# A change to a kernel

A Trainium2 kernel in raw Bass. Each change is traced through the code before it is run; then its result is given, and at the end why.

## The inputs

The reference program's inputs, by name, type and shape:

~~~text
x: float32 [32, 128, 128]
cond_1024: float32 [32, 128]
ctx_1024: float32 [32, 77, 128]
L0_xcond_W_mod: float32 [128, 768]
L0_xcond_b_mod: float32 [768]
L0_xcond_W_qkv: float32 [128, 384]
L0_xcond_b_qkv: float32 [384]
L0_xcond_W_proj: float32 [128, 128]
L0_xcond_b_proj: float32 [128]
L0_xcond_W_qc: float32 [128, 128]
L0_xcond_b_qc: float32 [128]
L0_xcond_W_kvc: float32 [128, 256]
L0_xcond_b_kvc: float32 [256]
L0_xcond_W_cproj: float32 [128, 128]
L0_xcond_b_cproj: float32 [128]
L0_xcond_W_mlp1: float32 [128, 512]
L0_xcond_b_mlp1: float32 [512]
L0_xcond_W_mlp2: float32 [512, 128]
L0_xcond_b_mlp2: float32 [128]
~~~

## The kernel

This version passes the check below. Parts that the changes do not touch are left out, as marked.

~~~python
from contextlib import ExitStack
import concourse.bass as bass
from concourse import mybir
B, T, C = 32, 128, 128
H, D = 16, 8
S = 77
F = 512
G = 2
NPAIR = B // G
GT, GS = G * T, G * S
NF = F // 128
MG = 4
NGRP = B // MG
NU = 8
TICKS = 2 * NU
EPS = 1e-6
SCALE = float(D) ** -0.5
COMBOS = [(0, 0), (0, 1), (0, 2), (1, 0), (1, 1), (2, 0)]
NCMB = len(COMBOS)
ZROW = D * NCMB
MROW = 126
def self_max(t):
    return ("here", t) if t < NU else None
def self_exp(t):
    return ("here", t - NU) if t >= NU else None
def self_pv(t):
    return ("here", t - NU - 1) if t > NU else ("back1", NU - 1) if t == 0 else None
def cross_max(t):
    return ("back2", t - NU) if t >= NU else None
def cross_exp(t):
    return ("back3", t) if t < NU else None
def cross_pv(t):
    return ("back3", t - 1) if 1 <= t <= NU else None
def ring(*streams):
    return [(n, *f(t)) for t in range(TICKS) for n, f in streams if f(t)]
MAX_RING = ring(("self", self_max), ("cross", cross_max))
EXP_RING = ring(("self", self_exp), ("cross", cross_exp))
MISC = [("max_c1", "back3", 0), ("o_t", "back1", 1), ("ctx_t", "back1", 0), ("x_t", "ahead", 0),
        ("ob_t", "back1", 1), ("max_s0", "here", 0), ("qk", "ahead", 1), ("proj", "back1", 0), ("v", "ahead", 1),
        ("y_t", "back1", 0), ("max_s1", "here", 1), ("oc_t", "back3", 1), ("kv_c", "back1", 0), ("obc_t", "back3", 1),
        ("max_c0", "back2", 0), ("x1_t", "back1", 1), ("proj_c", "back3", 0), ("q_c", "back1", 1)]
BANK = {name: bank for name, _, bank in MISC}
class Pair:
    def __init__(self, i, k):
        self.i, self.k = i, k
        self.n = 2 * i + k
        self.par = k % 2
        self.turn = i + k // 2
    def exists(self):
        return not isinstance(self.n, int) or 0 <= self.n < NPAIR
    def first(self, m=1):
        return isinstance(self.n, int) and self.n < m
    def shift(self, d):
        return Pair(self.i, self.k + d)
class Slot:
    def __init__(self, i, k):
        here = Pair(i, k)
        self.pairs = {"far": here.shift(2), "ahead": here.shift(1), "here": here,
                      "back1": here.shift(-1), "back2": here.shift(-2), "back3": here.shift(-3)}
        self.i, self.k = i, k
    def pair(self, whose):
        p = self.pairs[whose]
        return p if p.exists() else None
    def unit(self, use):
        return (self.pair(use[0]), use[1]) if use and self.pair(use[0]) else None
    def last(self, n=0):
        return isinstance(self.i, int) and 2 * self.i + self.k == LAST_SLOT - n
    def before(self):
        return Slot(self.i, self.k - 1)
    def bank_before(self, uses, stream, u):
        at = next(n for n, (name, _, unit) in enumerate(uses) if (name, unit) == (stream, u))
        bank, slot = at % 2, self
        for _ in range(3 * len(uses)):
            at -= 2
            if at < 0:
                slot, at = slot.before(), at + len(uses)
            name, whose, unit = uses[at]
            if slot.pairs[whose].exists():
                return bank, (name, slot.pairs[whose], unit)
        return bank, None
    def job_before(self, name):
        names = [m[0] for m in MISC]
        slot, at = self, names.index(name)
        for _ in range(4 * len(MISC)):
            at -= 1
            if at < 0:
                slot, at = slot.before(), len(MISC) - 1
            job, whose, bank = MISC[at]
            if bank == BANK[name] and slot.pairs[whose].exists():
                return job, slot.pairs[whose]
        return None
FIRST_SLOT, LAST_SLOT = -2, NPAIR + 2
LOOP = (2, (NPAIR - 2) // 2)
def slots(engine, emit):
    for s in range(FIRST_SLOT, 2 * LOOP[0]):
        emit(Slot(s // 2, s % 2))
    with engine.Fori(LOOP[0], LOOP[1]) as i:
        emit(Slot(i, 0))
        emit(Slot(i, 1))
    for s in range(2 * LOOP[1], LAST_SLOT + 1):
        emit(Slot(s // 2, s % 2))
def block_kernel(nc, x, cond, ctx, w_mod, b_mod, w_qkv, b_qkv, w_proj, b_proj, w_qc, b_qc, w_kvc, b_kvc,
                 w_cproj, b_cproj, w_mlp1, b_mlp1, w_mlp2, b_mlp2, out):
    f32, bf16 = mybir.dt.float32, mybir.dt.bfloat16
    ALU, ACT, AX = mybir.AluOpType, mybir.ActivationFunctionType, mybir.AxisListType
    es = ExitStack()
    with es:
        def sb(name, shape, dt=f32):
            return es.enter_context(nc.sbuf_tensor(name, shape, dt))
        def pairbuf(name, shape, dt=f32):
            return [sb(f"{name}{i}", shape, dt) for i in range(2)]
        sems = {}
        def sem(name):
            sems[name] = es.enter_context(nc.semaphore(name))
            return sems[name]
# ... lines 116 to 127 left out
        bmod_sb = sb("bmod_sb", [C, 6])
        bdh = sb("bdh", [C, 4])
        bv_sb = sb("bv_sb", [C, 2])
        bo_sb = sb("bo_sb", [C, 3])
# ... lines 132 to 142 left out
        mhalf = sb("mhalf", [128, MG])
        qk_st = pairbuf("qk_st", [128, H, 2, GT], bf16)
        qkc_st = pairbuf("qkc_st", [128, H, 2, GT], bf16)
        v_m = pairbuf("v_m", [T, G, H, 32])
        vc_m = pairbuf("vc_m", [T, G, H, 32])
        ln = {}
        for kind, rows in (("x", T), ("ctx", S), ("x1", T)):
            ln[kind] = dict(rows=rows, stats=sb(f"{kind}_stats", [rows, G, 6]), mv=sb(f"{kind}_mv", [rows, G, 2]),
                            ve=sb(f"{kind}_ve", [rows, G]), rstd=sb(f"{kind}_rstd", [rows, G]),
                            xn=sb(f"{kind}_n", [rows, G, C]))
        xmT = sb("xmT", [C, GT])
        cT = sb("cT", [C, GS])
        x1T = sb("x1T", [C, GT])
        qkp = sb("qkp", [C, 2, 3, GT], bf16)
        qkcp = sb("qkcp", [C, 2, 3, GT], bf16)
        qkr = sb("qkr", [C, 2, GT])
        qcx = sb("qcx", [C, GT])
        kcx = sb("kcx", [C, GS])
        qcr = sb("qcr", [C, GT])
        kcr = sb("kcr", [C, GS])
        mx = sb("mx", [T, G, H])
        mxc = sb("mxc", [T, G, H])
        nm = sb("nm", [T, G, 2, H], bf16)
        nmc = sb("nmc", [T, G, 2, H], bf16)
        nmT = sb("nmT", [2 * H, G, T], bf16)
        nmcT = sb("nmcT", [2 * H, G, T], bf16)
        p_s = [sb(f"p_s{i}", [T, 4, T]) for i in range(2)]
        p_c = [sb(f"p_c{i}", [T, 4, T]) for i in range(2)]
        att = {}
        for kind in ("s", "c"):
            att[kind] = dict(sum=sb(f"{kind}_sum", [128, G, 2, T]),
                             rden=sb(f"{kind}_rden", [T, 2 * G, 8]),
                             o=sb(f"{kind}_o", [T, 2 * G, 8, D]))
        oT = sb("oT", [C, GT])
        ocT = sb("ocT", [C, GT])
        yT = sb("yT", [C, GT])
        bc3 = sb("bc3", [C, 3], bf16)
        bcr = sb("bcr", [C, 1])
# ... lines 181 to 192 left out
        ps = [es.enter_context(nc.psum_tensor(f"ps{i}", [128, 512], f32)) for i in range(8)]
        ps_max, ps_st, ps_o, ps_oc, ps_misc = ps[0:2], ps[2:4], ps[4], ps[5], ps[6:8]
        ps_nt, ps_h, ps_y, ps_yt = ps[4], ps[0:4], ps[5], ps[7]
        for name in ("w_in wm_in wq_in bm_in bd_in b_in x_in0 x_in1 x_in2 x_in3 c_in0 c_in1 c_in2 c_in3 z_pool z_dve zq_set zk_set zv_set zvc_set zs1_in zc0_in zc1_in "
                     "pad_set id_set wdh_set cond_t condT_set "
                     "tanh_set sig_set silu_set mod_ps mod_set bo_ps bo_set gb_set bc1_set bcr_set bc2_set bc3_set bc_ps bc_set "
                     "xt_ps qk_ps v_ps ctxt_ps kvc_ps proj_ps yt_ps x1t_ps qc_ps projc_ps mts_ps mtc_ps "
                     "smax_ps smaxc_ps st_ps stc_ps pv_ps pvc_ps ot_ps obt_ps oct_ps obct_ps "
                     "xmT_set qk0_set v_set cT_set kvc0_set y_set x1T_set qc0_set exp_set expc_set "
                     "sum_set sumc_set oT_set ocT_set "
                     "qkr_set kcr_set qcr_set mx_set mxc_set nmh_set nm_set nmch_set nmc_set nmT_set "
                     "nmcT_set rden_set o_set rdenc_set oc_set x1_set x2_set "
                     "qk1_set qk2_set kc1_set kc2_set qc1_set qc2_set "
                     "qk_in0 qk_in1 qkc_in0 qkc_in1 m_in0 m_in1 mc_in0 mc_in1 "
                     "m_stats_set m_mv_set m_ve_set m_rstd_set m_n_set m_nt_ps m_nT_set m_h_ps m_hT_set m_y_ps "
                     "m_y_set m_yt_ps m_out_set out0 out1").split():
            sem(name)
        for name in ("SP", "Pool", "DVE"):
            sem(f"held_{name}")
        for kind in ln:
            for what in ("stats", "mv", "ve", "rstd", "n"):
                sem(f"{kind}_{what}_set")
        def w(eng, name, value):
            eng.wait_ge(sems[name], value)
        def hold(eng, name, value):
            eng.wait_ge(sems[name], value)
            eng.sem_inc(sems[f"held_{eng.engine.name}"], 1)
        EMPTIED = {"proj": ("y_set", lambda p: p.n + 1), "max_c1": ("nmcT_set", lambda p: 2 * p.n + 2),
                   "y_t": ("x1_set", lambda p: p.n + 1), "ctx_t": ("cT_set", lambda p: p.n + 1),
                   "kv_c": ("kvc0_set", lambda p: p.n + 1), "x1_t": ("x1T_set", lambda p: p.n + 1),
                   "max_s0": ("nmT_set", lambda p: 2 * p.n + 1), "q_c": ("qc0_set", lambda p: p.n + 1),
                   "x_t": ("xmT_set", lambda p: p.n + 1), "qk": ("qkr_set", lambda p: p.n + 1),
                   "max_s1": ("nmT_set", lambda p: 2 * p.n + 2), "proj_c": ("x2_set", lambda p: p.n + 1),
                   "v": ("v_set", lambda p: p.n + 1),
                   "max_c0": ("nmcT_set", lambda p: 2 * p.n + 1), "o_t": ("o_set", lambda p: p.n + 1),
                   "ob_t": ("oT_set", lambda p: p.n + 1), "oc_t": ("oc_set", lambda p: p.n + 1),
                   "obc_t": ("ocT_set", lambda p: p.n + 1)}
        def batch(p, b):
            return bass.ds(2 * p.n + b, 1) if not isinstance(p.n, int) else slice(2 * p.n + b, 2 * p.n + b + 1)
        def batches(p):
            return bass.ds(2 * p.n, G) if not isinstance(p.n, int) else slice(2 * p.n, 2 * p.n + G)
        def column(tile, p, b):
            return tile[:, batch(p, b)]
        key_parts = [qkcp[:, 1, n].rearrange("c (b k) -> c b k", b=G)[:, :, 0:S] for n in range(3)]
        u32 = mybir.dt.uint32
        block = es.enter_context(nc.Block())
        @block.sync
        def _(sp):
            def o_rows(src):
                return src.rearrange("(j r m) c -> r j m c", r=2, m=2 * D)
            q4 = B // 4
            def load(n):
                sp.dma_start(xs[:, n * q4:(n + 1) * q4],
                             x[n * q4:(n + 1) * q4].rearrange("b t c -> t b c")).then_inc(sems[f"x_in{n}"], 16)
                sp.dma_start(ctx_sb[:, n * q4:(n + 1) * q4],
                             ctx[n * q4:(n + 1) * q4].rearrange("b t c -> t b c")).then_inc(sems[f"c_in{n}"], 16)
# ... lines 249 to 251 left out
            for dst, src in ((wqkv_sb, w_qkv), (wqc_sb, w_qc), (wkvc_sb, w_kvc)):
                sp.dma_start(dst[:], src).then_inc(sems["wq_in"], 16)
            with nc.allow_non_contiguous_dma(reason="bias columns"):
                sp.dma_start(bmod_sb[:], b_mod.rearrange("(k c) -> c k", k=6)).then_inc(sems["bm_in"], 16)
                for n, (src, at) in enumerate(((b_qkv, 0), (b_qkv, C), (b_qc, 0), (b_kvc, 0))):
                    sp.dma_start(bdh[:, n:n + 1],
                                 src[at:at + C].rearrange("(h d o) -> d h o", d=D, o=1)).then_inc(sems["bd_in"], 16)
                for n, (src, at) in enumerate(((b_qkv, 2 * C), (b_kvc, C))):
# ... lines 260 to 272 left out
            def stack(dst, parts, name):
                for c, (a, b) in enumerate(COMBOS):
                    sp.dma_start(dst[D * c:D * c + D], parts[:].rearrange("c a p t -> c (a p) t")[:, a:b + 4:b + 3 - a]
                                 ).then_inc(sems[name], 16)
            def max_rows(dst, b, src, name):
                sp.dma_start(dst[MROW:MROW + 2, :, 0, b * T:(b + 1) * T], src[:, b]).then_inc(sems[name], 16)
            def slot(s):
                a, h, f, e = (s.pair(n) for n in ("ahead", "here", "back2", "back3"))
                if e:
                    w(sp, "nmcT_set", 2 * e.n + 2)
                    max_rows(qkc_st[e.par], 1, nmcT, f"mc_in{e.par}")
                if f:
                    if f.first(2):
                        w(sp, f"zc{f.par}_in", 16 * 5)
                    hold(sp, "kc2_set", f.n + 1)
                    hold(sp, "qc2_set", f.n + 1)
                    if not f.first(2):
                        w(sp, "stc_ps", NU * (f.n - 1))
                    stack(qkc_st[f.par], qkcp, f"qkc_in{f.par}")
                if h:
                    w(sp, "nmT_set", 2 * h.n + 1)
                    max_rows(qk_st[h.par], 0, nmT, f"m_in{h.par}")
                    w(sp, "nmT_set", 2 * h.n + 2)
                    max_rows(qk_st[h.par], 1, nmT, f"m_in{h.par}")
                if a:
                    if a.first(2) and a.n == 1:
                        w(sp, "zs1_in", 16 * 2)
                    hold(sp, "qk2_set", a.n + 1)
                    if not a.first(2):
                        w(sp, "st_ps", NU * (a.n - 1))
                    if a.first():
                        w(sp, "zq_set", 1)
                        w(sp, "zk_set", 1)
                    stack(qk_st[a.par], qkp, f"qk_in{a.par}")
                if a and a.first():
                    sp.dma_start(qk_st[1][ZROW:MROW], qk_st[0][ZROW:MROW]).then_inc(sems["zs1_in"], 16)
                    sp.dma_start(qk_st[1][MROW:128, :, 1], qk_st[0][MROW:128, :, 1]).then_inc(sems["zs1_in"], 16)
                    for par in range(2):
                        done = sems[f"zc{par}_in"]
                        sp.dma_start(qkc_st[par][ZROW:MROW], qk_st[0][ZROW:MROW]).then_inc(done, 16)
                        for b in range(G):
                            sp.dma_start(qkc_st[par][MROW:128, :, 1, b * T:b * T + S],
                                         qk_st[0][MROW:128, :, 1, b * T:b * T + S]).then_inc(done, 16)
                            sp.dma_start(qkc_st[par][MROW:128, :, 1, b * T + S:(b + 1) * T],
                                         qk_st[0][ZROW:ZROW + 2, :, 1, b * T + S:(b + 1) * T]).then_inc(done, 16)
                if f:
                    w(sp, "nmcT_set", 2 * f.n + 1)
                    max_rows(qkc_st[f.par], 0, nmcT, f"mc_in{f.par}")
            slots(sp, slot)
            def store(g, par):
                w(sp, "m_out_set", g + 1)
                src = m_out[par][:]
                at = bass.ds(g, 1) if not isinstance(g, int) else slice(g, g + 1)
                dst = out.rearrange("(g b) t c -> g t b c", b=MG)[at].rearrange("o t b c -> t (o b) c")
                sp.dma_start(dst, src).then_inc(sems[f"out{par}"], 16)
# ... lines 328 to 333 left out
        def _(pool):
# ... lines 335 to 343 left out
            def rstd(kind, p):
                L = ln[kind]
                w(pool, f"{kind}_mv_set", p.n + 1)
                nc.gpsimd.tensor_tensor(L["ve"][:], L["mv"][:, :, 1], eps_sb[0:L["rows"], 0:G],
                                        ALU.add).then_inc(sems[f"{kind}_ve_set"], 1)
                w(pool, f"{kind}_ve_set", p.n + 1)
                if not p.first():
                    w(pool, f"{kind}_n_set", p.n)
                nc.gpsimd.tensor_tensor(L["rstd"][:], L["ve"][:], mhalf[0:L["rows"], 0:G],
                                        ALU.pow).then_inc(sems[f"{kind}_rstd_set"], 1)
            def parts(p, rest, dst, left, mid, last, loaded):
                if not p.first():
                    q = p.shift(-1)
                    w(pool, f"{loaded}{q.par}", 16 * NCMB * (q.turn + 1))
                hold(pool, left, p.n + 1)
                nc.gpsimd.tensor_copy(dst[1], rest).then_inc(sems[mid], 1)
                w(pool, mid, p.n + 1)
                nc.gpsimd.tensor_tensor(dst[2], rest, dst[1], ALU.subtract).then_inc(sems[last], 1)
            def leave(p, whole, first, rest, ready, name):
                w(pool, ready, p.n + 1)
                nc.gpsimd.tensor_tensor(rest, whole, first, ALU.subtract).then_inc(sems[name], 1)
            def slot(s):
                far, a, h, d, f = (s.pair(n) for n in ("far", "ahead", "here", "back1", "back2"))
                if f:
                    leave(f, qcx[:], qkcp[:, 0, 0], qcr[:], "qc0_set", "qcr_set")
                    parts(f, qcr[:], [qkcp[:, 0, n] for n in range(3)], "qcr_set", "qc1_set", "qc2_set", "qkc_in")
                if a:
                    parts(a, qkr[:], [qkp[:, :, n] for n in range(3)], "qkr_set", "qk1_set", "qk2_set", "qk_in")
                if d:
                    rstd("x1", d)
                if h:
                    rstd("ctx", h)
                if d:
                    leave(d, kcx[:].rearrange("c (b k) -> c b k", b=G), key_parts[0],
                          kcr[:].rearrange("c (b k) -> c b k", b=G), "kvc0_set", "kcr_set")
                    parts(d, kcr[:].rearrange("c (b k) -> c b k", b=G), key_parts, "kcr_set", "kc1_set", "kc2_set", "qkc_in")
                if far:
                    rstd("x", far)
                    if far.first():
                        pool.wait_ge(sems["wq_in"], 16 * 3)
                        for n, (src, at) in enumerate(((wqkv_sb, 0), (wqkv_sb, C), (wqc_sb, 0), (wkvc_sb, 0))):
                            nc.gpsimd.tensor_copy(wdh[:, n].rearrange("c (d h) -> c d h", d=D),
                                                  src[:, at:at + C].rearrange("c (h d) -> c d h", d=D)).then_inc(sems["wdh_set"], 1)
                        nc.gpsimd.memset(qk_st[0][:, :, 1].bitcast(u32), 0).then_inc(sems["z_pool"], 1)
                        pool.wait_ge(sems["z_pool"], 5)
                        nc.gpsimd.memset(qk_st[0][96:128, :, 1].bitcast(u32), 0x3F803F80).then_inc(sems["zk_set"], 1)
                        hold(pool, "zk_set", 1)
            slots(pool, slot)
            def m_rstd_step(g, first=False):
                w(pool, "m_mv_set", g + 1)
                nc.gpsimd.tensor_tensor(m_ve[:], m_mv[:, :, 1], eps_sb[:, 0:MG], ALU.add).then_inc(sems["m_ve_set"], 1)
                w(pool, "m_ve_set", g + 1)
                nc.gpsimd.tensor_tensor(m_rstd[:], m_ve[:], mhalf[:, 0:MG], ALU.pow).then_inc(sems["m_rstd_set"], 1)
# ... lines 397 to 399 left out
        def _(dve):
# ... lines 401 to 407 left out
            def tables():
                dve.wait_ge(sems["mod_ps"], 1)
                dve.wait_ge(sems["bm_in"], 16)
                for k in range(6):
                    last = nc.vector.tensor_scalar(mod[:, k], ps_max[0][:, k * B:(k + 1) * B], bmod_sb[:, k:k + 1],
                                                   1.0 if k in (1, 4) else 0.0, ALU.add, ALU.add)
                last.then_inc(sems["mod_set"], 1)
# ... lines 415 to 431 left out
            def stats(kind, p, src):
                L = ln[kind]
                for b in range(G):
                    last = nc.vector.bn_stats(L["stats"][:, b], src(b))
                last.then_inc(sems[f"{kind}_stats_set"], 1)
            def aggregate(kind, p):
                L = ln[kind]
                hold(dve, f"{kind}_stats_set", p.n + 1)
                for b in range(G):
                    last = nc.vector.bn_aggr(L["mv"][:, b], L["stats"][:, b])
                last.then_inc(sems[f"{kind}_mv_set"], 1)
            def normalise(kind, p, src, taken):
                L = ln[kind]
                w(dve, f"{kind}_rstd_set", p.n + 1)
                if not p.first():
                    w(dve, taken, p.n)
                for b in range(G):
                    last = nc.vector.tensor_scalar(L["xn"][:, b], src(b), L["mv"][:, b, 0:1], L["rstd"][:, b:b + 1],
                                                   ALU.subtract, ALU.mult)
                last.then_inc(sems[f"{kind}_n_set"], 1)
            def arrived(name, p, rest_at):
                if p.first():
                    dve.wait_ge(sems[f"{name}0"], 16)
                elif isinstance(p.n, int) and p.n == rest_at:
                    for n in range(1, 4):
                        dve.wait_ge(sems[f"{name}{n}"], 16)
            def x_of(p):
                return lambda b: xs[:, batch(p, b)].rearrange("t o c -> t (o c)")
            def ctx_of(p):
                return lambda b: ctx_sb[:, batch(p, b)].rearrange("t o c -> t (o c)")
            def maxima(p, u, s, stream, ready, mxt, keys, done):
                b, c = divmod(u, 4)
                bank, _ = s.bank_before(MAX_RING, stream, u)
                w(dve, ready, NU * p.n + u + 1)
                src = ps_max[bank][:, :].rearrange("q (j k) -> q j k", j=4)[:, :, 0:keys]
                nc.vector.reduce_max(mxt[:, b].rearrange("q (j i) -> q j i", i=4)[:, :, c], src,
                                     AX.X).then_inc(sems[done], 1)
            def minus_max(p, b, mxt, nmt, counted, high, both, taken):
                w(dve, counted, NU * p.n + 4 * b + 4)
                if not p.first():
                    w(dve, taken, 2 * p.n + b - 1)
                nc.vector.tensor_scalar(nmt[:, b, 0], mxt[:, b], -1.0, None, ALU.mult).then_inc(sems[high], 1)
                w(dve, high, 2 * p.n + b + 1)
                nc.vector.scalar_tensor_tensor(nmt[:, b, 1], mxt[:, b], -1.0, nmt[:, b, 0], ALU.mult,
                                               ALU.subtract).then_inc(sems[both], 1)
            def attention_out(p, kind, job, ready, rden_name, name, taken):
                src = ps_misc[BANK[job]][:].rearrange("q (r m x) -> q r m x", r=2 * G, x=2 * D)
                w(dve, ready, p.n + 1)
                nc.vector.reciprocal(att[kind]["rden"][:], src[:, :, :, D]).then_inc(sems[rden_name], 1)
                if not p.first():
                    w(dve, taken, p.n)
                w(dve, rden_name, p.n + 1)
                nc.vector.tensor_tensor(att[kind]["o"][:], src[:, :, :, 0:D],
                                        att[kind]["rden"][:].unsqueeze(3).to_broadcast([T, 2 * G, 8, D]),
                                        ALU.mult).then_inc(sems[name], 1)
            def rest(psum, bias, part, dst):
                return nc.vector.scalar_tensor_tensor(dst, psum, bias, part, ALU.add, ALU.subtract)
            def residual(p, ready, job, name):
                w(dve, ready, p.n + 1)
                nc.vector.tensor_tensor(xs[:, batches(p)], xs[:, batches(p)],
                                        ps_misc[BANK[job]][:, 0:GT].rearrange("t (b c) -> t b c", b=G),
                                        ALU.add).then_inc(sems[name], 1)
            def around(tiles, keys, n, done):
                for vt in tiles:
                    last = nc.vector.memset(vt[:], 0.0)
                last.then_inc(sems["z_dve"], 1)
                dve.wait_ge(sems["z_dve"], n)
                for vt in tiles:
                    for s_ in range(2):
                        last = nc.vector.memset(vt[0:keys].rearrange("t b (m s) n -> t (b m) s n", s=2)[
                            :, :, s_, 2 * D * s_ + D:2 * D * s_ + D + 1], 1.0)
                last.then_inc(sems[done], 1)
            def group(g):
                return bass.ds(MG * g, MG) if not isinstance(g, int) else slice(MG * g, MG * g + MG)
            def one(g, b):
                at = bass.ds(MG * g + b, 1) if not isinstance(g, int) else slice(MG * g + b, MG * g + b + 1)
                return xs[:, at].rearrange("t o c -> t (o c)")
# ... lines 509 to 525 left out
            def m_residual(g, par, first=False):
                w(dve, "m_yt_ps", g + 1)
                if not first:
                    w(dve, f"out{par}", 16 * (g // 2) if isinstance(g, int) else 8 * (g - par))
                nc.vector.tensor_tensor(m_out[par][:], xs[:, group(g)],
                                        ps_yt[:, :].rearrange("t (b c) -> t b c", b=MG), ALU.add).then_inc(sems["m_out_set"], 1)
            def slot(s):
                far, a, h, d, f, e = (s.pair(n) for n in ("far", "ahead", "here", "back1", "back2", "back3"))
                for t in range(TICKS):
                    if t == 6 and s.last(1):
                        dve.wait_ge(sems["x2_set"], NPAIR - 2)
                        m_norm(0, 0, True)
                    if t == 0 and s.last():
# ... lines 539 to 565 left out
                    if t == 6 and a:
                        w(dve, "qk0_set", a.n + 1)
                        if not a.first():
                            w(dve, "qk2_set", a.n)
                        rest(ps_misc[BANK["qk"]][:, 0:GT], bdh[:, 0:1], qkp[:, 0, 0], qkr[:, 0])
                        rest(ps_misc[BANK["qk"]][:, GT:2 * GT], bdh[:, 1:2], qkp[:, 1, 0],
                             qkr[:, 1]).then_inc(sems["qkr_set"], 1)
                    if t == 9 and d:
                        hold(dve, "x1_set", d.n + 1)
                        stats("x1", d, x_of(d))
                        aggregate("x1", d)
                    if t == 10 and h:
                        arrived("c_in", h, 2 * LOOP[0] - 1)
                        stats("ctx", h, ctx_of(h))
                        aggregate("ctx", h)
                    if t == 14:
                        if e:
                            residual(e, "projc_ps", "proj_c", "x2_set")
                        if far:
                            arrived("x_in", far, 2 * LOOP[0])
                            stats("x", far, x_of(far))
                            aggregate("x", far)
                            if far.first():
                                around(v_m, T, 1, "zv_set")
                    if t == 15:
                        if h:
                            normalise("ctx", h, ctx_of(h), "ctxt_ps")
                if a and a.first():
                    bias_tables()
                    nc.vector.memset(qkcp[:].bitcast(u32), 0).then_inc(sems["pad_set"], 1)
                    around(vc_m, S, 2, "zvc_set")
            slots(dve, slot)
            dve.wait_ge(sems["x2_set"], NPAIR)
            m_norm(2, 0)
            m_residual(0, 0, True)
            m_norm(3, 1)
            m_residual(1, 1, True)
            with dve.Fori(1, NGRP // 2 - 1) as i:
                m_norm(2 * i + 2, 0)
                m_residual(2 * i, 0)
                m_norm(2 * i + 3, 1)
# ... lines 607 to 610 left out
        def _(act):
            act.wait_ge(sems["condT_set"], 1)
            nc.scalar.activation(tanh_c[:], condT[:], ACT.Tanh, scale=0.5).then_inc(sems["tanh_set"], 1)
            def exps(p, u, s, stream, ready, dst, name, pv):
                bank, _ = s.bank_before(EXP_RING, stream, u)
                w(act, ready, NU * p.n + u + 1)
                if u >= 2 or not p.first():
                    w(act, pv, NU * p.n + u - 1)
                nc.scalar.activation(dst[u % 2][:].rearrange("k j q -> k (j q)"), ps_st[bank][:, :],
                                     ACT.Exp, scale=SCALE).then_inc(sems[name], 1)
            def values(dst, keys, src):
                for s_ in range(2):
                    for b in range(G):
                        last = nc.scalar.activation(
                            dst[0:keys, b].rearrange("t (m s) n -> t m s n", s=2)[:, :, s_, 2 * D * s_:2 * D * s_ + D],
                            src[:, b * C:(b + 1) * C].rearrange("t (m s d) -> t m s d", s=2, d=D)[:, :, s_, :], ACT.Copy)
                return last
            def empty_max(p, b, job, ready, dst, name, loaded):
                w(act, ready, 2 * p.n + b + 1)
                if not p.first():
                    q = p.shift(-1)
                    w(act, f"{loaded}{q.par}", 16 * G * (q.turn + 1))
                nc.scalar.activation(dst[:, b], ps_misc[BANK[job]][:].bitcast(bf16)[0:2 * H, 0:T],
                                     ACT.Copy).then_inc(sems[name], 1)
            def sums(p, kind, src, ready, name, taken):
                w(act, ready, NU * p.n + NU)
                if not p.first():
                    w(act, taken, p.n)
                nc.scalar.activation(att[kind]["sum"][:].rearrange("c b r q -> c (b r q)"), src[:, :],
                                     ACT.Copy).then_inc(sems[name], 1)
            def copy(dst, src, ready, p, name, taken):
                w(act, ready, p.n + 1)
                if not p.first():
                    w(act, taken, p.n)
                nc.scalar.activation(dst, src, ACT.Copy).then_inc(sems[name], 1)
            def one(tile, g, b):
                return tile[:, bass.ds(MG * g + b, 1) if not isinstance(g, int) else slice(MG * g + b, MG * g + b + 1)]
            def m_modulate(g, par, first=False):
                w(act, "m_nt_ps", g + 1)
                for b in range(MG):
                    last = nc.scalar.activation(m_nT[par][:, b * T:(b + 1) * T], ps_nt[:, b * T:(b + 1) * T], ACT.Identity,
                                                bias=one(mod[:, 3], g, b), scale=one(mod[:, 4], g, b))
                last.then_inc(sems["m_nT_set"], 1)
            def m_gelu(g, par, chunks=range(NF)):
                for k in chunks:
                    w(act, "m_h_ps", NF * g + k + 1)
                    nc.scalar.activation(hT[par][:, k], ps_h[k][:, :], ACT.Gelu_apprx_tanh,
                                         bias=b1_sb[:, k:k + 1]).then_inc(sems["m_hT_set"], 1)
            def m_gate(g, par, first=False):
                w(act, "m_y_ps", g + 1)
                for b in range(MG):
                    last = nc.scalar.activation(m_y[par][:, b * T:(b + 1) * T], ps_y[:, b * T:(b + 1) * T], ACT.Identity,
                                                bias=one(gb_m, g, b), scale=one(mod[:, 5], g, b))
                last.then_inc(sems["m_y_set"], 1)
            def slot(s):
                a, h, d, f, e = (s.pair(n) for n in ("ahead", "here", "back1", "back2", "back3"))
                for t in range(TICKS):
# ... lines 668 to 683 left out
                    if t == 4 and a:
# ... lines 685 to 689 left out
                        for b in range(G):
                            last = nc.scalar.activation(xmT[:, b * T:(b + 1) * T],
                                                        ps_misc[BANK["x_t"]][:, b * T:(b + 1) * T], ACT.Identity,
                                                        bias=column(mod[:, 0], a, b), scale=column(mod[:, 1], a, b))
                        last.then_inc(sems["xmT_set"], 1)
                    if t == 5 and d:
                        copy(oT[:], ps_misc[BANK["ob_t"]][:, 0:GT], "obt_ps", d, "oT_set", "proj_ps")
                    if t == 6 and a:
                        w(act, "qk_ps", a.n + 1)
                        src = ps_misc[BANK["qk"]]
                        if a.first():
                            act.wait_ge(sems["bd_in"], 16 * 4)
                        else:
                            q = a.shift(-1)
                            w(act, f"qk_in{q.par}", 16 * NCMB * (q.turn + 1))
                        nc.scalar.activation(qkp[:, 0, 0], src[:, 0:GT], ACT.Identity, bias=bdh[:, 0:1])
                        nc.scalar.activation(qkp[:, 1, 0], src[:, GT:2 * GT], ACT.Identity,
                                             bias=bdh[:, 1:2]).then_inc(sems["qk0_set"], 1)
                    if t == 7 and d:
                        w(act, "proj_ps", d.n + 1)
                        if not d.first():
                            w(act, "yt_ps", d.n)
                        for b in range(G):
                            last = nc.scalar.activation(yT[:, b * T:(b + 1) * T],
                                                        ps_misc[BANK["proj"]][:, b * T:(b + 1) * T], ACT.Identity,
                                                        bias=column(gb_a, d, b), scale=column(mod[:, 2], d, b))
                        last.then_inc(sems["y_set"], 1)
                    if t == 8 and a:
                        w(act, "v_ps", a.n + 1)
                        if a.first():
                            act.wait_ge(sems["zv_set"], 1)
                        if not a.first(2):
                            w(act, "pv_ps", NU * (a.n - 1))
                        values(v_m[a.par], T, ps_misc[BANK["v"]][:, 0:G * C]).then_inc(sems["v_set"], 1)
                    if t == 9 and e:
                        sums(e, "c", ps_oc, "pvc_ps", "sumc_set", "oct_ps")
                    if t == 11 and d:
                        w(act, "kvc_ps", d.n + 1)
                        src = ps_misc[BANK["kv_c"]]
                        if d.first():
                            act.wait_ge(sems["pad_set"], 1)
                            act.wait_ge(sems["zvc_set"], 1)
                        else:
                            q = d.shift(-1)
                            w(act, f"qkc_in{q.par}", 16 * NCMB * (q.turn + 1))
                            w(act, "kcr_set", d.n)
                        nc.scalar.activation(key_parts[0], src[:, 0:GS].rearrange("c (b k) -> c b k", b=G), ACT.Identity,
                                             bias=bdh[:, 3:4])
                        nc.scalar.activation(kcx[:], src[:, 0:GS], ACT.Identity, bias=bdh[:, 3:4])
                        if not d.first(2):
                            w(act, "pvc_ps", NU * (d.n - 1))
                        values(vc_m[d.par], S, src[0:S, GS:GS + G * C]).then_inc(sems["kvc0_set"], 1)
                    if t == 10 and s.last():
                        m_gelu(0, 0, range(0, 2))
                    if t == 12 and e:
                        copy(ocT[:], ps_misc[BANK["obc_t"]][:, 0:GT], "obct_ps", e, "ocT_set", "projc_ps")
                    if t == 14 and d:
                        w(act, "x1t_ps", d.n + 1)
                        nc.scalar.activation(x1T[:], ps_misc[BANK["x1_t"]][:, 0:GT], ACT.Copy).then_inc(sems["x1T_set"], 1)
                    if t == 15 and d:
                        w(act, "qc_ps", d.n + 1)
                        if not d.first():
                            q = d.shift(-1)
                            w(act, f"qkc_in{q.par}", 16 * NCMB * (q.turn + 1))
                            w(act, "qcr_set", d.n)
                        nc.scalar.activation(qkcp[:, 0, 0], ps_misc[BANK["q_c"]][:, 0:GT], ACT.Identity, bias=bdh[:, 2:3])
                        nc.scalar.activation(qcx[:], ps_misc[BANK["q_c"]][:, 0:GT], ACT.Identity,
                                             bias=bdh[:, 2:3]).then_inc(sems["qc0_set"], 1)
                    use = s.unit(self_exp(t))
                    if use:
                        exps(*use, s, "self", "st_ps", p_s, "exp_set", "pv_ps")
                    use = s.unit(cross_exp(t))
                    if use:
                        exps(*use, s, "cross", "stc_ps", p_c, "expc_set", "pvc_ps")
                if s.last():
                    m_gelu(0, 0, range(2, NF))
            slots(act, slot)
            m_gate(0, 0)
            m_gelu(1, 1)
            m_modulate(2, 0)
            m_gate(1, 1)
            with act.Fori(1, NGRP // 2 - 1) as i:
                for k in range(2):
                    m_gelu(2 * i + k, k)
                    m_modulate(2 * i + k + 1, (k + 1) % 2)
                    m_gate(2 * i + k, k)
            m_gelu(NGRP - 2, 0)
            m_modulate(NGRP - 1, 1)
            m_gate(NGRP - 2, 0)
            m_gelu(NGRP - 1, 1)
            m_gate(NGRP - 1, 1)
        @block.tensor
        def _(pe):
# ... lines 783 to 790 left out
            def bank(s, name):
                before = s.job_before(name)
                if before:
                    job, p = before
                    name_, count = EMPTIED[job]
                    w(pe, name_, count(p))
                return ps_misc[BANK[name]]
            def scores(p, u, dst, st, keys, counted):
                b, c = divmod(u, 4)
                for j in range(4):
                    h = 4 * j + c
                    last = mm(dst[:, j * T:j * T + keys], st[p.par][0:MROW, h, 0, b * T:(b + 1) * T],
                              st[p.par][0:MROW, h, 1, b * T:b * T + keys], start=True, stop=True)
                last.then_inc(sems[counted], 1)
            def scores_t(p, u, dst, st, counted):
                b, c = divmod(u, 4)
                for j in range(4):
                    h = 4 * j + c
                    last = mm(dst[:, j * T:(j + 1) * T], st[p.par][:, h, 1, b * T:(b + 1) * T],
                              st[p.par][:, h, 0, b * T:(b + 1) * T], start=True, stop=True)
                last.then_inc(sems[counted], 1)
            def values(p, u, probs, dst, vt, counted):
                b, c = divmod(u, 4)
                r, s_ = divmod(c, 2)
                at = (b * 2 + r) * T
                for j in range(4):
                    last = mm(dst[32 * j:32 * j + 32, at:at + T], vt[p.par][:, b, 4 * j + c], probs[u % 2][:, j],
                              start=(s_ == 0), stop=(s_ == 1))
                last.then_inc(sems[counted], 1)
            def ring_bank(s, uses, tiles, stream, u, names):
                n, before = s.bank_before(uses, stream, u)
                if before:
                    name, q, unit = before
                    w(pe, names[name], NU * q.n + unit + 1)
                return tiles[n]
            def m_transpose(g, par, first=False):
                w(pe, "m_n_set", g + 1)
                if not first:
                    w(pe, "m_nT_set", g)
                for b in range(MG):
                    last = tr(ps_nt[:, b * T:(b + 1) * T], m_n[par][:, b], ident[:])
                last.then_inc(sems["m_nt_ps"], 1)
            def m_up(g, par, first=False, chunks=range(NF)):
                w(pe, "m_nT_set", g + 1)
                for k in chunks:
                    if not first:
                        w(pe, "m_hT_set", NF * g - NF + k + 1)
                    mm(ps_h[k][:, :], w1_sb[:, k * 128:(k + 1) * 128], m_nT[par][:], start=True,
                       stop=True).then_inc(sems["m_h_ps"], 1)
            def m_down(g, par, first=False):
                if not first:
                    w(pe, "m_y_set", g)
                for k in range(NF):
                    w(pe, "m_hT_set", NF * g + k + 1)
                    last = mm(ps_y[:, :], w2_sb[:, k], hT[par][:, k], start=(k == 0), stop=(k == NF - 1))
                last.then_inc(sems["m_y_ps"], 1)
            def m_back(g, par, first=False):
                w(pe, "m_y_set", g + 1)
                if not first:
                    w(pe, "m_out_set", g)
                for b in range(MG):
                    last = tr(ps_yt[:, b * C:(b + 1) * C], m_y[par][:, b * T:(b + 1) * T], ident[:])
                last.then_inc(sems["m_yt_ps"], 1)
            def slot(s):
# ... lines 855 to 857 left out
                def transposed(job, kind, p, rows, counted):
                    dst = bank(s, job)
                    w(pe, f"{kind}_n_set", p.n + 1)
                    for b in range(G):
                        last = tr(dst[:, b * rows:(b + 1) * rows], ln[kind]["xn"][:, b], ident[0:rows, 0:rows])
                    last.then_inc(sems[counted], 1)
                def flip(job, p, srcs, ready, counted):
                    dst = bank(s, job)
                    w(pe, ready, p.n + 1)
                    for n, src in enumerate(srcs):
                        last = tr(dst[:, n * 128:(n + 1) * 128], src, ident[:])
                    last.then_inc(sems[counted], 1)
                def flip_sums(job, kind, p, ready, counted):
                    flip(job, p, [att[kind]["sum"][:, b, r] for b in range(G) for r in range(2)], ready, counted)
                def flip_out(job, kind, p, ready, counted):
                    flip(job, p, [att[kind]["o"][:, 2 * b:2 * b + 2].rearrange("q r m d -> q (r m d)") for b in range(G)],
                         ready, counted)
                def flip_y(job, src, p, ready, counted):
                    flip(job, p, [src[:, b * T:(b + 1) * T] for b in range(G)], ready, counted)
                def project(job, p, weights, src, ready, counted, cols=GT):
                    dst = bank(s, job)
                    w(pe, ready, p.n + 1)
                    mm(dst[:, 0:cols], weights, src, start=True, stop=True).then_inc(sems[counted], 1)
                def max_t(job, p, b, src, ready, counted):
                    dst = bank(s, job)
                    w(pe, ready, 2 * p.n + b + 1)
                    tr(dst[:].bitcast(bf16)[0:2 * H, 0:T], src[:, b].rearrange("q r h -> q (r h)"),
                       ident16[:]).then_inc(sems[counted], 1)
                for t in range(TICKS):
# ... lines 887 to 930 left out
                    if s.last(1) and t == 7:
                        pe.wait_ge(sems["sum_set"], NPAIR)
                        m_transpose(0, 0, True)
                    if s.last():
                        if t in (1, 3):
                            pe.wait_ge(sems["mxc_set"], NU * NPAIR)
                            m_up(0, 0, True, (t // 2,))
                        if t == 5:
                            m_transpose(1, 1)
                        if t in (8, 10):
                            pe.wait_ge(sems["expc_set"], NU * NPAIR)
                            m_up(0, 0, True, (t // 2 - 2,))
                        if t == 12:
# ... lines 944 to 957 left out
                    if t == 5 and a:
# ... lines 959 to 962 left out
                        mm(dst[:, 0:GT], wdh[:, 0], xmT[:], start=True, stop=True)
                        mm(dst[:, GT:2 * GT], wdh[:, 1], xmT[:], start=True, stop=True).then_inc(sems["qk_ps"], 1)
                    if t == 6 and d:
                        project("proj", d, wproj_sb[:], oT[:], "oT_set", "proj_ps")
# ... lines 967 to 987 left out
                    if t == 11 and e:
                        flip_out("obc_t", "c", e, "oc_set", "obct_ps")
                    if t == 12 and f:
                        max_t("max_c0", f, 0, nmc, "nmc_set", "mtc_ps")
                    if t == 13 and d:
                        transposed("x1_t", "x1", d, T, "x1t_ps")
                    if t == 13 and e:
                        dst = bank(s, "proj_c")
                        w(pe, "ocT_set", e.n + 1)
                        mm(dst[:, 0:G * C], ones3[:], bc_rows[:].unsqueeze(1).to_broadcast([3, G, C]), start=True, stop=False)
                        for b in range(G):
                            last = mm(dst[:, b * C:(b + 1) * C], ocT[:, b * T:(b + 1) * T], wcproj_sb[:], start=False,
                                      stop=(b == G - 1))
                        last.then_inc(sems["projc_ps"], 1)
                    if t == 14 and d:
                        project("q_c", d, wdh[:, 2], x1T[:], "x1T_set", "qc_ps")
                if a and a.first():
                    pe.wait_ge(sems["w_in"], 16 * 6)
                    pe.wait_ge(sems["b_in"], 16 * 8)
                    mm(ps_max[1][:, 0:1], wproj_sb[:], bv_sb[:, 0:1], start=True, stop=True)
                    mm(ps_max[1][:, 1:2], wcproj_sb[:], bv_sb[:, 1:2], start=True, stop=True).then_inc(sems["bo_ps"], 1)
                    pe.wait_ge(sems["bc3_set"], 1)
                    tr(ps_max[1][:].bitcast(bf16)[0:3, 0:C], bc3[:], ident16[:]).then_inc(sems["bc_ps"], 1)
                    pe.wait_ge(sems["bc_set"], 1)
            slots(pe, slot)
            pe.wait_ge(sems["sumc_set"], NPAIR)
            m_down(0, 0, True)
            m_up(1, 1, chunks=range(2, NF))
            m_back(0, 0, True)
            m_transpose(2, 0)
            m_down(1, 1)
            with pe.Fori(1, NGRP // 2 - 1) as i:
                for k in range(2):
                    m_up(2 * i + k, k)
                    m_back(2 * i + k - 1, (k + 1) % 2)
                    m_transpose(2 * i + k + 1, (k + 1) % 2)
                    m_down(2 * i + k, k)
            m_up(NGRP - 2, 0)
            m_back(NGRP - 3, 1)
            m_transpose(NGRP - 1, 1)
            m_down(NGRP - 2, 0)
            m_up(NGRP - 1, 1)
            m_back(NGRP - 2, 0)
            m_down(NGRP - 1, 1)
            m_back(NGRP - 1, 1)
_INS = ["x", "cond_1024", "ctx_1024"] + ["L0_xcond_" + n for n in (
    "W_mod", "b_mod", "W_qkv", "b_qkv", "W_proj", "b_proj", "W_qc", "b_qc", "W_kvc", "b_kvc", "W_cproj", "b_cproj",
    "W_mlp1", "b_mlp1", "W_mlp2", "b_mlp2")]
def kernel(**inputs):
# ... lines 1037 to 1041 left out
    for name in _INS:
        a = np.ascontiguousarray(inputs[name])
        arrays[name] = a
        args.append(nc.dram_tensor(name, a.shape, mybir.dt.from_np(a.dtype), kind="ExternalInput").ap())
    args.append(nc.dram_tensor("out", (B, T, C), mybir.dt.float32, kind="ExternalOutput").ap())
# ... lines 1047 to 1050 left out
~~~

## The check

Each version is built for the chip and then run in the instruction-level simulator with its race detector on. The run must end, and the outputs must be finite and agree with the reference within bounds. A version can fail by a data race, a semaphore race, a deadlock, NaN or inf, wrong values, a read of memory that it has not written, or a refusal by the build. The simulator fills memory that was never written with NaN and refuses most reads of bytes that still belong to an earlier tile.

## Change 1, to the kernel above

~~~diff
--- before.py
+++ after.py
@@ -38,7 +38,7 @@
 MISC = [("max_c1", "back3", 0), ("o_t", "back1", 1), ("ctx_t", "back1", 0), ("x_t", "ahead", 0),
         ("ob_t", "back1", 1), ("max_s0", "here", 0), ("qk", "ahead", 1), ("proj", "back1", 0), ("v", "ahead", 1),
         ("y_t", "back1", 0), ("max_s1", "here", 1), ("oc_t", "back3", 1), ("kv_c", "back1", 0), ("obc_t", "back3", 1),
-        ("max_c0", "back2", 0), ("x1_t", "back1", 1), ("proj_c", "back3", 0), ("q_c", "back1", 1)]
+        ("max_c0", "back2", 1), ("x1_t", "back1", 0), ("proj_c", "back3", 1), ("q_c", "back1", 0)]
 BANK = {name: bank for name, _, bank in MISC}
 class Pair:
     def __init__(self, i, k):
@@ -156,7 +156,6 @@
         qkp = sb("qkp", [C, 2, 3, GT], bf16)
         qkcp = sb("qkcp", [C, 2, 3, GT], bf16)
         qkr = sb("qkr", [C, 2, GT])
-        qcx = sb("qcx", [C, GT])
         kcx = sb("kcx", [C, GS])
         qcr = sb("qcr", [C, GT])
         kcr = sb("kcr", [C, GS])
@@ -220,7 +219,7 @@
         EMPTIED = {"proj": ("y_set", lambda p: p.n + 1), "max_c1": ("nmcT_set", lambda p: 2 * p.n + 2),
                    "y_t": ("x1_set", lambda p: p.n + 1), "ctx_t": ("cT_set", lambda p: p.n + 1),
                    "kv_c": ("kvc0_set", lambda p: p.n + 1), "x1_t": ("x1T_set", lambda p: p.n + 1),
-                   "max_s0": ("nmT_set", lambda p: 2 * p.n + 1), "q_c": ("qc0_set", lambda p: p.n + 1),
+                   "max_s0": ("nmT_set", lambda p: 2 * p.n + 1), "q_c": ("qcr_set", lambda p: p.n + 1),
                    "x_t": ("xmT_set", lambda p: p.n + 1), "qk": ("qkr_set", lambda p: p.n + 1),
                    "max_s1": ("nmT_set", lambda p: 2 * p.n + 2), "proj_c": ("x2_set", lambda p: p.n + 1),
                    "v": ("v_set", lambda p: p.n + 1),
@@ -365,7 +364,6 @@
             def slot(s):
                 far, a, h, d, f = (s.pair(n) for n in ("far", "ahead", "here", "back1", "back2"))
                 if f:
-                    leave(f, qcx[:], qkcp[:, 0, 0], qcr[:], "qc0_set", "qcr_set")
                     parts(f, qcr[:], [qkcp[:, 0, n] for n in range(3)], "qcr_set", "qc1_set", "qc2_set", "qkc_in")
                 if a:
                     parts(a, qkr[:], [qkp[:, :, n] for n in range(3)], "qkr_set", "qk1_set", "qk2_set", "qk_in")
@@ -588,6 +586,11 @@
                             if far.first():
                                 around(v_m, T, 1, "zv_set")
                     if t == 15:
+                        if d:
+                            w(dve, "qc0_set", d.n + 1)
+                            if not d.first():
+                                w(dve, "qc2_set", d.n)
+                            rest(ps_misc[BANK["q_c"]][:, 0:GT], bdh[:, 2:3], qkcp[:, 0, 0], qcr[:]).then_inc(sems["qcr_set"], 1)
                         if h:
                             normalise("ctx", h, ctx_of(h), "ctxt_ps")
                 if a and a.first():
@@ -723,6 +726,26 @@
                         values(v_m[a.par], T, ps_misc[BANK["v"]][:, 0:G * C]).then_inc(sems["v_set"], 1)
                     if t == 9 and e:
                         sums(e, "c", ps_oc, "pvc_ps", "sumc_set", "oct_ps")
+                    if t == 10 and s.last():
+                        m_gelu(0, 0, range(0, 2))
+                    if t == 12 and e:
+                        copy(ocT[:], ps_misc[BANK["obc_t"]][:, 0:GT], "obct_ps", e, "ocT_set", "projc_ps")
+                    if t == 14 and d:
+                        w(act, "x1t_ps", d.n + 1)
+                        nc.scalar.activation(x1T[:], ps_misc[BANK["x1_t"]][:, 0:GT], ACT.Copy).then_inc(sems["x1T_set"], 1)
+                    use = s.unit(self_exp(t))
+                    if use:
+                        exps(*use, s, "self", "st_ps", p_s, "exp_set", "pv_ps")
+                    use = s.unit(cross_exp(t))
+                    if use:
+                        exps(*use, s, "cross", "stc_ps", p_c, "expc_set", "pvc_ps")
+                    if t == 15 and d:
+                        w(act, "qc_ps", d.n + 1)
+                        if not d.first():
+                            q = d.shift(-1)
+                            w(act, f"qkc_in{q.par}", 16 * NCMB * (q.turn + 1))
+                        nc.scalar.activation(qkcp[:, 0, 0], ps_misc[BANK["q_c"]][:, 0:GT], ACT.Identity,
+                                             bias=bdh[:, 2:3]).then_inc(sems["qc0_set"], 1)
                     if t == 11 and d:
                         w(act, "kvc_ps", d.n + 1)
                         src = ps_misc[BANK["kv_c"]]
@@ -739,28 +762,6 @@
                         if not d.first(2):
                             w(act, "pvc_ps", NU * (d.n - 1))
                         values(vc_m[d.par], S, src[0:S, GS:GS + G * C]).then_inc(sems["kvc0_set"], 1)
-                    if t == 10 and s.last():
-                        m_gelu(0, 0, range(0, 2))
-                    if t == 12 and e:
-                        copy(ocT[:], ps_misc[BANK["obc_t"]][:, 0:GT], "obct_ps", e, "ocT_set", "projc_ps")
-                    if t == 14 and d:
-                        w(act, "x1t_ps", d.n + 1)
-                        nc.scalar.activation(x1T[:], ps_misc[BANK["x1_t"]][:, 0:GT], ACT.Copy).then_inc(sems["x1T_set"], 1)
-                    if t == 15 and d:
-                        w(act, "qc_ps", d.n + 1)
-                        if not d.first():
-                            q = d.shift(-1)
-                            w(act, f"qkc_in{q.par}", 16 * NCMB * (q.turn + 1))
-                            w(act, "qcr_set", d.n)
-                        nc.scalar.activation(qkcp[:, 0, 0], ps_misc[BANK["q_c"]][:, 0:GT], ACT.Identity, bias=bdh[:, 2:3])
-                        nc.scalar.activation(qcx[:], ps_misc[BANK["q_c"]][:, 0:GT], ACT.Identity,
-                                             bias=bdh[:, 2:3]).then_inc(sems["qc0_set"], 1)
-                    use = s.unit(self_exp(t))
-                    if use:
-                        exps(*use, s, "self", "st_ps", p_s, "exp_set", "pv_ps")
-                    use = s.unit(cross_exp(t))
-                    if use:
-                        exps(*use, s, "cross", "stc_ps", p_c, "expc_set", "pvc_ps")
                 if s.last():
                     m_gelu(0, 0, range(2, NF))
             slots(act, slot)
~~~

### Trace

1. The hunks in order.
 - MISC: max_c0 moves from bank 0 to 1, x1_t from 1 to 0, proj_c from 0 to 1, q_c from 1 to 0. BANK and job_before follow.
 - The buffer qcx [C, GT] is removed.
 - EMPTIED["q_c"] changes from qc0_set to qcr_set.
 - Pool slot: leave(f, qcx...) is removed, so Pool no longer increments qcr_set.
 - DVE t == 15: it waits qc0_set and qc2_set, runs rest from ps_misc into qcr, and increments qcr_set.
 - ACT: the blocks for t == 10, 12, 14, the exps and q_c now stand before the t == 11 block. Within q_c the wait `w(act, "qcr_set", d.n)` and the qcx write are gone, and qc0_set rides on the qkcp write.

2. Does any reader of qcx remain? The printed users were the Pool leave and the ACT write, and both are removed. New producer of qcr: DVE for pair d, `rest(ps_misc[BANK["q_c"]][:, 0:GT], bdh[:, 2:3], qkcp[:, 0, 0], qcr[:])`. It has one PSUM input, one [C, 1] scalar, one bf16 SBUF tensor and an fp32 SBUF output. The Trainium skill's PSUM page allows VectorE at most one tensor input from PSUM, pointer scalars not counted, so the operands are legal. The value is psum + bias - high part, as qcx - qkcp was.

3. Handshake on qcr. For pair 0, DVE waits qc0_set >= 1, writes, and qcr_set becomes 1. Pool, one slot later, runs `hold(pool, left, p.n + 1)` with qcr_set >= 1. For pair 1, DVE waits qc2_set >= 1, which Pool raises after both its reads: the copy is ordered by the wait on qc1_set, and the subtract carries qc2_set. Pair 15 waits 15 in the same way. qcr_set has a single incrementing engine. Closed.

4. The removed ACT wait on qcr_set: is qkcp[:, 0, 0] overwritten while DVE still reads it? For pair d, ACT waits qkc_in of pair d-1. That DMA follows SP's hold on qc2_set, which follows Pool's wait on qcr_set, which DVE's read raises. The chain covers it for pairs 1 to 15, and pair 0 has no earlier reader.

5. Could the ACT reorder block? At t == 11 the self exp of unit 3 now precedes kv_c; it needs st_ps unit 3 and pv_ps up to unit 1, neither of which needs kvc0_set of that pair. The next printed job that needs kvc0_set in bank 0 is x1_t at PE t == 13. At t == 15 exp unit 7 precedes the q_c evacuation; max_c1 of the next slot is the first job needing q_c emptied. The lines that issue scores_t and pv are left out, so the exact tick is not printed, but `self_exp`, `cross_exp`, `self_pv` and `cross_pv` place them by tick. No cycle appears.

6. New bank chains, run by hand for a middle slot.
 - Bank 0: max_c1, ctx_t, x_t, max_s0, proj, y_t, kv_c, x1_t, q_c.
 - Bank 1: o_t, ob_t, qk, v, max_s1, oc_t, obc_t, max_c0, proj_c.
 - max_c0 (PE t == 12) now waits ocT_set of back3. ACT does that copy at t == 12 before its exp of tick 12, with obct_ps from PE t == 11. No cycle.
 - x1_t (t == 13) waits kvc0_set, from ACT t == 11.
 - proj_c still follows max_c0, and q_c still follows x1_t.
 - o_t of the next slot waits x2_set, from DVE t == 14 of the earlier slot.
 - max_c1 of the next slot waits qcr_set, from DVE t == 15. qcr_set also implies that ACT has read, since DVE waits qc0_set. Two readers of bank 0 are therefore ordered.

7. First trips. In slot -2 only "far" exists; in slot -1 "ahead" is pair 0. job_before skips absent pairs by `slot.pairs[whose].exists()`. In slot 1, pair 0 is back1, so x1_t and q_c run while max_c0 and proj_c do not exist; bank 1 then chains from v or max_s1. No unwritten semaphore is awaited.

8. The last trip, and the aliases: `ps_nt, ps_h, ps_y, ps_yt = ps[4], ps[0:4], ps[5], ps[7]`, and ps_misc is ps[6:8]. So ps_yt is misc bank 1. LAST_SLOT is 18, where back3 is pair 15 and the nearer pairs do not exist. Misc jobs left there include max_c1, oc_t, obc_t and proj_c.
 - Before: proj_c used ps[6], which the MLP never touches. The last use of ps[7] was obc_t, whose ACT read raises ocT_set = 16, and PE itself waits for that before proj_c.
 - After: proj_c of pair 15 is written into ps[7], and DVE reads it at t == 14: `residual(e, "projc_ps", "proj_c", "x2_set")`, columns 0 to 255 of ps[7], raising x2_set to 16.

9. Who next writes ps[7]? `m_back(0, 0, True)`, four transposes into ps_yt. With first=True it skips m_out_set, and waits only `w(pe, "m_y_set", g + 1)`, that is m_y_set >= 1. Is the DVE read of pair 15 ordered before it by some longer route?
 - m_y_set is raised by ACT m_gate(0), after m_y_ps >= 1 from PE m_down(0).
 - m_down(0) waits m_hT_set up to 4, from ACT gelu(0), after m_h_ps from PE m_up(0).
 - m_up(0) waits m_nT_set >= 1, from m_norm(0), which DVE ran in slot 17 at t == 6.
 - m_up(1, 1) needs m_nT_set >= 2 from group 1, whose transpose PE issues in slot 18 at t == 5, so its m_norm precedes DVE's t == 14.
 - `pe.wait_ge(sems["sumc_set"], NPAIR)` comes from ACT t == 9.
 
 None of these follows DVE t == 14 of slot 18.

10. Does x2_set = 16 reach PE otherwise? EMPTIED gives x2_set only to the next job in bank 1, which would be o_t of slot 19; no such slot exists. DVE waits x2_set >= NPAIR before m_norm(2, 0), and PE sees that first through m_n_set >= 3 in m_transpose(2, 0), which is issued after m_back(0). ACT has no printed wait on DVE's t == 14 work on this path. DVE reading slowly and PE writing early would collide in the same bank, columns and partitions. The skill's PSUM page says the hardware does not arbitrate such a pair; only a semaphore separates them.

11. Parts of the PE slot (944 to 957), m_norm and the DVE slot are left out. The printed code needed no x2_set wait on PE for ps[7] before the change, and the diff adds none.

12. Weighing. The qcr handshake, the ACT order and the steady-state bank chains close. One fault remains: in the tail, m_back(0) writes ps[7] with no printed wait ordering it after DVE's residual read of pair 15's proj_c. The work between them may usually separate them in time, so values could be right, but ordering is absent on every schedule. A race detector is expected to report this PSUM conflict, so the forecast is a data race; an unseen PE wait is the main route to a pass.

Verdict before the run: it fails with a data race (chance of passing: 27 in 100).

### Result

The version failed with a data race.

~~~text
PsumBankConflict: PSUM bank conflict (core 0): PE WRITE(ps7) and the earlier DVE READ(ps7) both use PSUM bank 7, partitions 0-31, and nothing orders them: the earlier instruction is DVE instruction #872 and engine PE is only synchronized with DVE instructions through #871.
Prior Instruction I-1875 : DVE TensorTensor wait:S[projc_ps]>=16 out=[dt.float32@xs_set+3840:[[4096, 128], [1, 256]]] in=[dt.float32@xs_set+3840:[[4096, 128], [1, 256]], dt.float32@ps7_set:[[512, 128], [1, 256]]] op=AluOpType.add  update:S[x2_set]++1
Current Instruction I-6255 :  PE Matmult wait:S[m_y_set]>=1 out=[dt.float32@ps7_set:[[512, 128], [1, 128]]] in=[dt.float32@ident_set:[[128, 128], [1, 128]], dt.float32@m_y0_set:[[512, 128], [1, 128]]] start_tensor_calc=True stop_tensor_calc=True is_transpose=True tile_size=(128, 128) tile_position=(0, 0) 
~~~

## Trying a fix

Step 9 found this fault: the reader is DVE #872, pair 15's residual (xs offset 3840 = 30 * 128), and the writer is m_back(0)'s transpose behind m_y_set >= 1. PE is ordered only through #871; it needs x2_set >= NPAIR before that write.

~~~diff
--- before.py
+++ after.py
@@ -1015,4 +1015,5 @@
             m_down(0, 0, True)
             m_up(1, 1, chunks=range(2, NF))
+            pe.wait_ge(sems["x2_set"], NPAIR)
             m_back(0, 0, True)
             m_transpose(2, 0)
~~~

The sixteenth x2_set increment rides on the residual that reads ps7, so the wait orders PE's first MLP write there after it. That residual needs projc_ps = 16, which PE issues in slot 18 before the new wait, so no cycle appears. Later m_back calls wait for m_out_set. ps6 has no MLP user. The remaining risk is a fault later in the run, or a dependence in the left-out DVE lines; both look small. Chance of passing: 93 in 100.

The patched version passed the check.

The run confirms that the `x2_set` wait clears the reported conflict and brings no deadlock in the check; the patched version was not run on a chip. It cures the fault and keeps the whole change. It gives up letting PE start `m_back(0, 0, True)` before the last residual ends; `m_transpose(2, 0)` already follows that through `m_n_set`. Beside the `sumc_set` wait the same line would also do, but would hold `m_down(0, 0, True)` too (not run).

## Why change 1 failed

The rule comes from the message and from the Trainium skill's PSUM page: two engines on one bank and quadrant must be ordered, because the hardware does not arbitrate. Before the change, `proj_c` stood in a bank that the MLP never touches, and PE's own wait on `ocT_set` covered `obc_t`. An overlap on a chip would raise an error and corrupt data; whether the two accesses would meet is not settled (not run).

The trace in hindsight. The forecast was right. Steps 8 to 10 decided it: the alias of `ps[7]`, the read that raises `x2_set` to 16, and the sole wait on `m_y_set`.

Step 9 is false in "m_nT_set >= 1, from m_norm(0)": `m_nT_set` is raised by ACT in `m_modulate`, after PE's `m_nt_ps`; normalisation reaches it only through that transpose. The conclusion stands.

Step 9's order of the second `m_norm` against t == 14 can be had from printed waits, though the DVE lines are left out: PE waits `m_n_set` in `m_transpose(1, 1)` at t == 5, before it raises `projc_ps` at t == 13, which DVE's t == 14 read awaits. Step 11's doubt about an unseen PE wait is settled: PE was synchronized only through #871. The patched version keeps the handshake, the steady-state chains and the ACT order of steps 3 to 7, and the check found no fault in them.

To carry over. When a job is moved to another PSUM bank, check every alias of that bank in later phases, and find the wait that orders the last reader in the final slot before the first write under the other name.
